# A change to a kernel

A Trainium2 kernel in Tile for eight cores. Each change is traced through the code before it is run; then its result is given, and at the end why.

## The inputs

From the reference program:

~~~python
kernel_name = 'mk_sandwich_d1_jaxref_r8_7156fe'
_drawn_inputs = setup_float32
def setup_float32(seed: int=0):
    np.random.seed(seed)
    _w = jnp.asarray
    def _L0_attn_setup():
        import jax, jax.numpy as jnp
        import numpy as np
        N_EMBD = 128
        N_HEAD = 16
        HEAD_SIZE = 64
        LN_EPS = 0.001
        key = jax.random.key(0)
        ks = jax.random.split(key, 7)
        B, S, D, H, E = (4, 256, N_EMBD, N_HEAD, HEAD_SIZE)
        x = jax.random.normal(ks[0], (B, S, D), dtype=jnp.float32)
        scale = 1.0 / np.sqrt(D)
        Wq = jax.random.normal(ks[1], (H, D, E), dtype=jnp.float32) * scale
        Wk = jax.random.normal(ks[2], (H, D, E), dtype=jnp.float32) * scale
        Wv = jax.random.normal(ks[3], (H, D, E), dtype=jnp.float32) * scale
        Wo = jax.random.normal(ks[4], (H * E, D), dtype=jnp.float32) * scale
        gamma = jnp.ones((D,), dtype=jnp.float32)
        beta = jnp.zeros((D,), dtype=jnp.float32)
        return {'x': x, 'Wq': Wq, 'Wk': Wk, 'Wv': Wv, 'Wo': Wo, 'gamma': gamma, 'beta': beta}
    _L0_attn_in = _L0_attn_setup()
    def _L0_ffn_setup():
        import jax, jax.numpy as jnp
        import numpy as np
        S, B, H, F, E, K = (256, 4, 128, 512, 8, 2)
        key = jax.random.key(0)
        k1, k2, k3, k4 = jax.random.split(key, 4)
        scale_h = 1.0 / np.sqrt(H)
        scale_f = 1.0 / np.sqrt(F)
        return {'x': jax.random.normal(k1, (S, B, H), dtype=jnp.float32), 'router_w': jax.random.normal(k2, (H, E), dtype=jnp.float32) * scale_h, 'w1': jax.random.normal(k3, (E, H, F), dtype=jnp.float32) * scale_h, 'w2': jax.random.normal(k4, (E, F, H), dtype=jnp.float32) * scale_f}
    _L0_ffn_in = _L0_ffn_setup()
    _d = {'L0_attn_x': _L0_attn_in['x'], 'L0_attn_Wq': _L0_attn_in['Wq'], 'L0_attn_Wk': _L0_attn_in['Wk'], 'L0_attn_Wv': _L0_attn_in['Wv'], 'L0_attn_Wo': _L0_attn_in['Wo'], 'L0_attn_gamma': _L0_attn_in['gamma'], 'L0_attn_beta': _L0_attn_in['beta'], 'L0_ffn_router_w': _L0_ffn_in['router_w'], 'L0_ffn_w1': _L0_ffn_in['w1'], 'L0_ffn_w2': _L0_ffn_in['w2']}
    _x0 = _d['L0_attn_x']
    _d['L0_attn_x'] = jax.random.normal(jax.random.fold_in(jax.random.key(0), 1), (16, 256, 128), dtype=_x0.dtype)
    del _x0
    return _d
def setup_float32(seed=0):
    import zlib
    import numpy as np
    out = dict(_drawn_inputs(seed))
    spreads = {'L0_attn_gamma': (1.0, 0.2), 'L0_attn_beta': (0.0, 0.1)}
    factors = {}
    for name, (base, spread) in spreads.items():
        noise = np.random.default_rng([zlib.crc32(name.encode()), seed]).standard_normal(out[name].shape)
        drawn = base * np.exp(spread * noise) if base else spread * noise
        out[name] = jnp.asarray(drawn.astype(out[name].dtype))
    for name, factor in factors.items():
        out[name] = (out[name] * factor).astype(out[name].dtype)
    return out
def setup_inputs():
    return {k: jnp.asarray(v).astype(jnp.bfloat16) for k, v in setup_float32(0).items()}
~~~

## The kernel

This version passes the check below.

~~~python
from contextlib import ExitStack
import concourse.bass as bass
from concourse import mybir
from concourse.libnrt import get_dma_mask_from_physical, logical_to_physical_core_id, PhysicalAddress
from concourse.masks import make_identity
F32 = mybir.dt.float32
BF = mybir.dt.bfloat16
ALU = mybir.AluOpType
ACTF = mybir.ActivationFunctionType
NBUF = {"p": 8, "pe": 8, "qk": 10, "hid": 4}
LIFT = {"SEND": 6.0}
CROSS = 0.19
SAME = {"P": 0.0, "A": 0.1, "V": 0.13, "G": 0.1, "S": 0.0}
class Node:
    def __init__(self, name, engs, emit, deps, alloc, frees, ready, after, row):
        self.name, self.engs, self.emit, self.deps = name, engs, emit, deps
        self.alloc, self.frees, self.ready, self.after, self.row = alloc, frees, ready, after, row
class Graph:
    def __init__(self):
        self.nodes, self.by = [], {}
    def add(self, name, engs, emit, deps=(), alloc=(), frees=(), ready=0.0, after=(), row=False):
        node = Node(name, engs, emit, list(deps), list(alloc), list(frees), ready, list(after), row)
        self.nodes.append(node)
        self.by[name] = node
    def priorities(self):
        succ = {n.name: [] for n in self.nodes}
        for n in self.nodes:
            for d in n.deps:
                succ[d].append((n.name, CROSS))
            for d in n.after:
                succ[d].append((n.name, 0.0))
        prio = {}
        def path(name):
            stack = [name]
            while stack:
                top = stack[-1]
                todo = [x for x, _ in succ[top] if x not in prio]
                if todo:
                    stack += todo
                    continue
                stack.pop()
                dur = min(self.by[top].engs.values())
                prio[top] = dur + max([prio[x] + lag for x, lag in succ[top]], default=0.0) + LIFT.get(top, 0.0)
            return prio[name]
        for n in self.nodes:
            path(n.name)
        return prio
    def order(self):
        prio = self.priorities()
        free_at = dict.fromkeys("PAVGS", 0.0)
        done, where, out = {}, {}, []
        slots = {tag: [0.0] * n for tag, n in NBUF.items()}
        held, left = {}, {}
        for n in self.nodes:
            for key in n.frees:
                left[key] = left.get(key, 0) + 1
        row_mode = False
        todo = list(self.nodes)
        while todo:
            options = {}
            for n in todo:
                if any(d not in done for d in n.deps):
                    continue
                start_buf = 0.0
                for tag, k in n.alloc:
                    start_buf = max(start_buf, sorted(slots[tag])[k - 1])
                if start_buf == float("inf"):
                    continue
                for eng, dur in n.engs.items():
                    t = max(free_at[eng], n.ready, start_buf + (CROSS if start_buf else 0.0))
                    for d in n.deps:
                        t = max(t, done[d] + (SAME[eng] if where[d] == eng else CROSS))
                    if eng == "P" and n.row != row_mode:
                        dur = dur + 0.1
                    options.setdefault(eng, []).append((t, -prio[n.name], dur, n))
            best = None
            for eng, cands in options.items():
                first = min(c[0] for c in cands)
                cand = min((c for c in cands if c[0] <= first + 0.15), key=lambda c: (c[1], c[0]))
                others = [o for e2, cs in options.items() if e2 != eng for o in cs if o[3] is cand[3]]
                if any(o[0] + o[2] < cand[0] + cand[2] - 1e-9 for o in others):
                    rest = [
                        c
                        for c in cands
                        if not any(
                            o[3] is c[3] and o[0] + o[2] < c[0] + c[2] - 1e-9
                            for e2, cs in options.items()
                            if e2 != eng
                            for o in cs
                        )
                    ]
                    if not rest:
                        continue
                    first = min(c[0] for c in rest)
                    cand = min((c for c in rest if c[0] <= first + 0.15), key=lambda c: (c[1], c[0]))
                if best is None or cand[0] < best[0]:
                    best = (cand[0], eng, cand[2], cand[3])
            t, eng, dur, n = best
            todo.remove(n)
            free_at[eng] = done[n.name] = t + dur
            where[n.name] = eng
            if eng == "P":
                row_mode = n.row
            for tag, k in n.alloc:
                for _ in range(k):
                    i = slots[tag].index(min(slots[tag]))
                    slots[tag][i] = float("inf")
                    held.setdefault((tag, n.name), []).append(i)
            for tag, owner in n.frees:
                left[(tag, owner)] -= 1
                if left[(tag, owner)] < len(held[(tag, owner)]):
                    slots[tag][held[(tag, owner)].pop(0)] = t + dur
            out.append((t, len(out), eng, n))
        out.sort(key=lambda o: (o[0], o[1]))
        return out
def input_shard_spec():
    return {"L0_attn_x": (("core_a", "core_b", "hbm"), None, None)}
def kernel(tc, ins, outs):
    nc = tc.nc
    out = outs[0]
    x = ins["L0_attn_x"]
    with ExitStack() as es:
        const = es.enter_context(tc.tile_pool(name="const", bufs=1))
        work = es.enter_context(tc.tile_pool(name="work", bufs=2))
        small = es.enter_context(tc.tile_pool(name="small", bufs=4))
        psum = es.enter_context(tc.tile_pool(name="psum", bufs=NBUF["p"], space=bass.MemoryType.PSUM))
        x_sb = const.tile([128, 4, 128], BF, name="x_sb")
        wq = const.tile([128, 16, 64], BF, name="wq")
        wk = const.tile([128, 16, 64], BF, name="wk")
        wv = const.tile([128, 16, 64], BF, name="wv")
        wo = const.tile([128, 8, 128], BF, name="wo")
        gam = const.tile([128, 128], BF, name="gam")
        bet = const.tile([128, 128], BF, name="bet")
        rwb = const.tile([128, 8], BF, name="rwb")
        rw = const.tile([128, 8], F32, name="rw")
        w1 = const.tile([128, 8, 512], BF, name="w1")
        w2 = const.tile([128, 8, 4, 128], BF, name="w2")
        ident = const.tile([128, 128], BF, name="ident")
        identf = const.tile([128, 128], F32, name="identf")
        xv = x[:, :, :].rearrange("b (n p) d -> b p n d", p=128)
        wqv = ins["L0_attn_Wq"][:, :, :].rearrange("h d e -> d h e")
        wkv = ins["L0_attn_Wk"][:, :, :].rearrange("h d e -> d h e")
        wvv = ins["L0_attn_Wv"][:, :, :].rearrange("h d e -> d h e")
        nc.sync.dma_start(out=x_sb[:, 0:2, :], in_=xv[0])
        nc.scalar.dma_start(out=x_sb[:, 2:4, :], in_=xv[1])
        for hf in range(2):
            hs = slice(8 * hf, 8 * hf + 8)
            nc.sync.dma_start(out=wq[:, hs, :], in_=wqv[:, hs, :])
            nc.scalar.dma_start(out=wk[:, hs, :], in_=wkv[:, hs, :])
            nc.sync.dma_start(out=wv[:, hs, :], in_=wvv[:, hs, :])
        nc.sync.dma_start(out=wo[:], in_=ins["L0_attn_Wo"][:, :].rearrange("(c p) d -> p c d", p=128))
        nc.sync.dma_start(out=gam[:], in_=ins["L0_attn_gamma"][:].partition_broadcast(128))
        nc.sync.dma_start(out=bet[:], in_=ins["L0_attn_beta"][:].partition_broadcast(128))
        nc.sync.dma_start(out=rwb[:], in_=ins["L0_ffn_router_w"][:, :])
        for e in range(0, 8, 4):
            nc.sync.dma_start(out=w1[:, e : e + 4, :], in_=ins["L0_ffn_w1"][e : e + 4, :, :].rearrange("e d f -> d e f"))
            nc.sync.dma_start(
                out=w2[:, e : e + 4, :, :],
                in_=ins["L0_ffn_w2"][e : e + 4, :, :].rearrange("e (p c) d -> p e c d", p=128),
            )
        nc.scalar.preload_act_table(ACTF.Exp)
        warm = const.tile([128, 512], BF, name="warm")
        nc.vector.memset(warm[:], 0.0)
        for _ in range(10):
            pw = psum.tile([128, 512], F32, name="pw", tag="p")
            nc.tensor.matmul(pw[:], lhsT=warm[:, 0:128], rhs=warm[:], start=True, stop=True)
        mhalf = const.tile([128, 4], F32, name="mhalf")
        nc.gpsimd.memset(mhalf[:], -0.5)
        make_identity(nc, ident[:])
        v65 = const.tile([128, 4, 16, 65], BF, name="v65")
        nc.gpsimd.memset(v65[:, :, :, 64:65], 1.0)
        xnb = const.tile([128, 4, 128], BF, name="xnb")
        xn = const.tile([128, 4, 128], F32, name="xn")
        xT = const.tile([128, 4, 128], BF, name="xT")
        rall = const.tile([128, 16, 4], F32, name="rall")
        heads = [const.tile([128, 8, 2, 128], BF, name=f"heads{b}") for b in range(2)]
        hTs = [const.tile([128, 8, 2, 128], BF, name=f"hT{b}") for b in range(2)]
        ones = const.tile([128, 1], F32, name="ones")
        flag = const.tile([1, 1], mybir.dt.int32, name="flag")
        x2s = [const.tile([128, 258 - 2 * b], BF, name=f"x2_{b}") for b in range(2)]
        ev0 = const.tile([128, 8, 258], BF, name="ev0")
        ev1 = const.tile([128, 8, 256], BF, name="ev1")
        redone = const.tile([128, 8, 256], BF, name="redone")
        anybad = const.tile([1, 1], F32, name="anybad")
        anybad_i = const.tile([1, 1], mybir.dt.int32, name="anybad_i")
        accs = [const.tile([128, 2, 128], F32, name=f"acc_{b}") for b in range(2)]
        gates = [const.tile([128, 2, 8], F32, name=f"g_{b}") for b in range(2)]
        x1ps = [const.tile([128, 2, 128], F32, name=f"x1p_{b}") for b in range(2)]
        xtTs = [const.tile([128, 2, 128], BF, name=f"xtT_{b}") for b in range(2)]
        T = {}
        def evac(eng, dst, src):
            if eng == "A":
                nc.scalar.copy(dst, src)
            else:
                nc.vector.tensor_copy(dst, src)
        def ln_nodes(g, key, src, eps, deps, ready=(0.0, 0.0), split=False):
            mv = const.tile([128, 2, 2], F32, name=f"mv_{key}")
            rs = const.tile([128, 2], F32, name=f"rs_{key}")
            st = const.tile([128, 2, 6], F32, name=f"st_{key}")
            T[key + "mv"], T[key + "rs"] = mv, rs
            def bn(i):
                return lambda e: nc.vector.bn_stats(out=st[:, i, :], in_=src()[:, i, :])
            def ag(i):
                return lambda e: nc.vector.bn_aggr(out=mv[:, i, :], in_=st[:, i, :])
            for i in range(2):
                g.add(f"{key}BN{i}", {"V": 0.202}, bn(i), [deps[i]] if deps else [], ready=ready[i])
            for i in range(2):
                g.add(f"{key}AG{i}", {"V": 0.075}, ag(i), [f"{key}BN{i}"])
            for i, part in enumerate((slice(0, 1), slice(1, 2)) if split else (slice(0, 2),)):
                n = part.stop - part.start
                def ep(e, part=part):
                    eng = nc.vector if e == "V" else nc.gpsimd
                    eng.tensor_scalar(out=rs[:, part], in0=mv[:, part, 1], scalar1=eps, scalar2=None, op0=ALU.add)
                def pw(e, part=part, n=n):
                    nc.gpsimd.tensor_tensor(out=rs[:, part], in0=rs[:, part], in1=mhalf[:, 0:n], op=ALU.pow)
                g.add(f"{key}EP{i}", {"G": 0.08}, ep, [f"{key}AG{i}"] if split else [f"{key}AG0", f"{key}AG1"])
                g.add(f"{key}PW{i}", {"G": 0.505 if split else 0.664}, pw, [f"{key}EP{i}"])
            T[key + "PW"] = [f"{key}PW0", f"{key}PW{int(split)}"]
        def x_nodes(g, b):
            key = f"x{b}"
            ln_nodes(g, key, lambda: x_sb[:, 2 * b : 2 * b + 2, :], 1e-5, None, ready=((11.1, 11.1), (11.6, 11.6))[b])
            mv, rs = T[key + "mv"], T[key + "rs"]
            def nb(i):
                n = 2 * b + i
                return lambda e: nc.vector.tensor_scalar(
                    out=xnb[:, n, :], in0=x_sb[:, n, :], scalar1=mv[:, i, 0:1], scalar2=rs[:, i : i + 1], op0=ALU.subtract, op1=ALU.mult
                )
            def nf(i):
                n = 2 * b + i
                return lambda e: nc.gpsimd.tensor_scalar(
                    out=xn[:, n, :], in0=x_sb[:, n, :], scalar1=mv[:, i, 0:1], scalar2=rs[:, i : i + 1], op0=ALU.subtract, op1=ALU.mult
                )
            for i in range(2):
                g.add(f"{key}NB{i}", {"V": 0.223}, nb(i), [T[key + "PW"][i]])
                g.add(f"{key}NF{i}", {"G": 0.763}, nf(i), [T[key + "PW"][i]])
            def tr(e):
                pt = T["pt"] = psum.tile([128, 2, 128], BF, name="pt", tag="p")
                for i in range(2):
                    nc.tensor.transpose(pt[:, i, :], xnb[:, 2 * b + i, :], ident[:])
            g.add(f"{key}TR", {"P": 0.14}, tr, [f"{key}NB0", f"{key}NB1"], alloc=[("p", 1)])
            g.add(
                f"{key}XT",
                {"V": 0.198, "A": 0.28},
                lambda e: evac(e, xT[:, 2 * b : 2 * b + 2, :], T.pop("pt")[:]),
                [f"{key}TR"],
                frees=[("p", f"{key}TR")],
            )
        def v_nodes(g, n, half):
            key = f"v{n}{half}"
            def mm(e):
                pv = T[key] = psum.tile([128, 8, 64], F32, name="pv", tag="p")
                nc.tensor.matmul(pv[:], lhsT=xT[:, n, :], rhs=wv[:, half * 8 : half * 8 + 8, :], start=True, stop=True)
            g.add(key, {"P": 0.263}, mm, [f"x{n // 2}XT"], alloc=[("p", 1)], ready=(14.0, 16.1)[half])
            g.add(
                key + "E",
                {"A": 0.478, "V": 0.598},
                lambda e: evac(e, v65[:, n, half * 8 : half * 8 + 8, 0:64], T.pop(key)[:]),
                [key],
                frees=[("p", key)],
            )
        def qk_mm(u):
            b, p = divmod(u, 8)
            pq = T[f"pq{u}"] = psum.tile([128, 2, 256], F32, name="pq", tag="p")
            rhs = xT[:, 2 * b : 2 * b + 2, :]
            nc.tensor.matmul(pq[:, 0, :], lhsT=wq[:, 2 * p : 2 * p + 2, :], rhs=rhs, start=True, stop=True)
            nc.tensor.matmul(pq[:, 1, :], lhsT=wk[:, 2 * p : 2 * p + 2, :], rhs=rhs, start=True, stop=True)
        def qk_evac(u, e):
            qk = T[f"qk{u}"] = work.tile([128, 2, 256], BF, name="qk", bufs=NBUF["qk"])
            evac(e, qk[:], T.pop(f"pq{u}")[:])
        def normalise(u, e):
            b, p = divmod(u, 8)
            if e == "A":
                for st in range(2):
                    for j in range(2):
                        nc.scalar.activation(
                            heads[b][:, p, st, 64 * j : 64 * j + 64],
                            T[f"a{u}"][:, st, j, 0:64],
                            ACTF.Copy,
                            scale=rall[:, u, 2 * st + j : 2 * st + j + 1],
                        )
                return
            nc.vector.tensor_tensor(
                out=heads[b][:, p, :, :].rearrange("p a (j e) -> p (a j) e", e=64),
                in0=T[f"a{u}"][:, :, :, 0:64].rearrange("p a j e -> p (a j) e"),
                in1=rall[:, u, :].unsqueeze(2).to_broadcast([128, 4, 64]),
                op=ALU.mult,
            )
        def reciprocal(u):
            nc.vector.reciprocal(rall[:, u, :], T[f"a{u}"][:, :, :, 64].rearrange("p a j -> p (a j)"))
        def unit_nodes(g, u):
            b, p = divmod(u, 8)
            g.add(f"QK{u}", {"P": 0.263}, lambda e: qk_mm(u), [f"x{b}XT"], alloc=[("p", 1)], ready=14.0 if p < 4 else 15.5)
            g.add(
                f"QKE{u}",
                {"A": 0.478, "V": 0.598},
                lambda e: qk_evac(u, e),
                [f"QK{u}"],
                alloc=[("qk", 1)],
                frees=[("p", f"QK{u}")],
            )
            def sc(e):
                qk = T[f"qk{u}"]
                ss = T[f"s{u}"] = [psum.tile([128, 384], F32, name="s", tag="p") for _ in range(2)]
                for c in range(2):
                    lo, hi = (0, 256) if c == 0 else (256, 384)
                    for j in range(2):
                        r = slice(64 * j, 64 * j + 64)
                        nc.tensor.matmul(
                            ss[j][:, lo:hi], lhsT=qk[r, 1, 128 * c : 128 * c + 128], rhs=qk[r, 0, 128 * c : 256], start=True, stop=True
                        )
            def ex(j):
                def emit(e):
                    if j == 0:
                        T[f"pe{u}"] = work.tile([128, 2, 3, 128], BF, name="pe", bufs=NBUF["pe"])
                    nc.scalar.activation(
                        T[f"pe{u}"][:, j, :, :].rearrange("p c s -> p (c s)"), T[f"s{u}"][j][:], ACTF.Exp, scale=0.125
                    )
                return emit
            def causal(e):
                pe = T[f"pe{u}"]
                nc.gpsimd.affine_select(
                    out=pe[:, :, 0::2, :],
                    in_=pe[:, :, 0::2, :],
                    pattern=[[0, 2], [0, 2], [1, 128]],
                    compare_op=ALU.is_ge,
                    fill=0.0,
                    base=0,
                    channel_multiplier=-1,
                )
            def av(e):
                pe = T[f"pe{u}"]
                a = T[f"a{u}"] = psum.tile([128, 2, 2, 65], F32, name="a", tag="p")
                for j in range(2):
                    h = 2 * p + j
                    nc.tensor.matmul(a[:, 0, j, :], lhsT=pe[:, j, 0, :], rhs=v65[:, 2 * b, h, :], start=True, stop=True)
                    nc.tensor.matmul(a[:, 1, j, :], lhsT=pe[:, j, 1, :], rhs=v65[:, 2 * b, h, :], start=True, stop=False)
                    nc.tensor.matmul(a[:, 1, j, :], lhsT=pe[:, j, 2, :], rhs=v65[:, 2 * b + 1, h, :], start=False, stop=True)
            g.add(f"S{u}", {"P": 0.2}, sc, [f"QKE{u}"], alloc=[("p", 2)], frees=[("qk", f"QKE{u}")], row=True)
            g.add(f"E{u}0", {"A": 0.371}, ex(0), [f"S{u}"], alloc=[("pe", 1)], frees=[("p", f"S{u}")])
            g.add(f"E{u}1", {"A": 0.371}, ex(1), [f"S{u}", f"E{u}0"], frees=[("p", f"S{u}")])
            g.add(f"C{u}", {"G": 0.579}, causal, [f"E{u}0", f"E{u}1"])
            h = p // 4
            g.add(
                f"AV{u}",
                {"P": 0.21},
                av,
                [f"C{u}", f"v{2 * b}{h}E", f"v{2 * b + 1}{h}E"],
                alloc=[("p", 1)],
                frees=[("pe", f"E{u}0")],
            )
            g.add(f"R{u}", {"V": 0.09}, lambda e: reciprocal(u), [f"AV{u}"])
            g.add(f"N{u}", {"V": 0.335, "A": 0.46}, lambda e: normalise(u, e), [f"R{u}"], frees=[("p", f"AV{u}")])
        def head_nodes(g, u, n):
            b, c = divmod(u, 8)
            def tr(e):
                ph = T[f"ph{u}"] = psum.tile([128, n, 2, 128], BF, name="ph", tag="p")
                for p in range(n):
                    for st in range(2):
                        nc.tensor.transpose(ph[:, p, st, :], heads[b][:, c + p, st, :], ident[:])
            g.add(f"HT{u}", {"P": 0.132 * n}, tr, [f"N{u + k}" for k in range(n)], alloc=[("p", 1)])
            g.add(
                f"HTE{u}",
                {"V": 0.065 + 0.133 * n, "A": 0.05 + 0.214 * n},
                lambda e: evac(e, hTs[b][:, c : c + n, :, :], T.pop(f"ph{u}")[:]),
                [f"HT{u}"],
                frees=[("p", f"HT{u}")],
            )
        def chain_nodes(g, b, groups):
            k = f"c{b}"
            z = const.tile([128, 2, 128], F32, name=f"z_{b}")
            x1 = const.tile([128, 2, 128], F32, name=f"x1_{b}")
            xt = const.tile([128, 2, 128], F32, name=f"xt_{b}")
            xtTf = const.tile([128, 2, 128], F32, name=f"xtTf_{b}")
            small8 = {n: const.tile([128, 2, 8], F32, name=f"{n}_{b}") for n in ("m8", "d", "sel", "t", "u", "e")}
            m8, d, sel, t, u, ee = (small8[n] for n in ("m8", "d", "sel", "t", "u", "e"))
            sm = const.tile([128, 2], F32, name=f"sm_{b}")
            gt = gates[b]
            def wo_mm(i):
                def emit(e):
                    if i == 0:
                        T[k + "y"] = psum.tile([128, 2, 128], F32, name="y", tag="p")
                    y = T[k + "y"][:, i, :]
                    nc.tensor.matmul(y, lhsT=identf[:], rhs=xn[:, 2 * b + i, :], start=True, stop=False)
                    for p in range(8):
                        nc.tensor.matmul(y, lhsT=hTs[b][:, p, i, :], rhs=wo[:, p, :], start=False, stop=(p == 7))
                return emit
            evs = [f"HTE{u0}" for u0 in groups]
            g.add(k + "WO0", {"P": 0.75}, wo_mm(0), evs + [f"x{b}NF0", "ID"], alloc=[("p", 1)])
            g.add(k + "WO1", {"P": 0.75}, wo_mm(1), evs + [f"x{b}NF1", k + "WO0"])
            ln_nodes(g, k + "y", lambda: T[k + "y"], 1e-3, [k + "WO0", k + "WO1"], split=b == 1)
            for i in range(2):
                def zg(e, i=i):
                    nc.vector.scalar_tensor_tensor(
                        out=z[:, i, :], in0=T[k + "y"][:, i, :], scalar=T[k + "ymv"][:, i, 0:1], in1=gam[:], op0=ALU.subtract, op1=ALU.mult
                    )
                g.add(f"{k}ZG{i}", {"V": 0.263}, zg, [f"{k}yAG{i}"], frees=[("p", k + "WO0")])
            for i in range(2):
                def zb(e, i=i):
                    nc.vector.scalar_tensor_tensor(
                        out=z[:, i, :], in0=z[:, i, :], scalar=T[k + "yrs"][:, i : i + 1], in1=bet[:], op0=ALU.mult, op1=ALU.add
                    )
                g.add(f"{k}ZB{i}", {"V": 0.263}, zb, [f"{k}ZG{i}", T[k + "yPW"][i]])
            ln_nodes(g, k + "z", lambda: z, 1e-5, [k + "ZB0", k + "ZB1"], split=b == 1)
            for i in range(2):
                def zc(e, i=i):
                    (nc.vector if e == "V" else nc.gpsimd).tensor_scalar(out=z[:, i, :], in0=z[:, i, :], scalar1=T[k + "zmv"][:, i, 0:1], scalar2=None, op0=ALU.subtract)
                g.add(f"{k}ZC{i}", {"V": 0.196, "G": 0.763}, zc, [f"{k}zAG{i}"])
            for i in range(2):
                def x1_(e, i=i):
                    nc.vector.scalar_tensor_tensor(
                        out=x1[:, i, :], in0=z[:, i, :], scalar=T[k + "zrs"][:, i : i + 1], in1=x_sb[:, 2 * b + i, :], op0=ALU.mult, op1=ALU.add
                    )
                def perm(e, i=i):
                    for j in range(2):
                        nc.sync.dma_start(out=x1ps[b][64 * i : 64 * i + 64, j, :], in_=x1[j::2, i, :])
                g.add(f"{k}X1{i}", {"V": 0.263}, x1_, [f"{k}ZC{i}", T[k + "zPW"][i]])
                g.add(f"{k}PM{i}", {"S": 1.2}, perm, [f"{k}X1{i}"])
            ln_nodes(g, k + "w", lambda: x1, 1e-5, [k + "X10", k + "X11"], split=b == 1)
            for i in range(2):
                def xt_(e, i=i):
                    (nc.vector if e == "V" else nc.gpsimd).tensor_scalar(
                        out=xt[:, i, :],
                        in0=x1[:, i, :],
                        scalar1=T[k + "wmv"][:, i, 0:1],
                        scalar2=T[k + "wrs"][:, i : i + 1],
                        op0=ALU.subtract,
                        op1=ALU.mult,
                    )
                def tr(e, i=i):
                    if i == 0:
                        T[k + "ptx"] = psum.tile([128, 2, 128], F32, name="ptx", tag="p")
                    nc.tensor.transpose(T[k + "ptx"][:, i, :], xt[:, i, :], identf[:])
                g.add(f"{k}XT{i}", {"V": 0.256, "G": 0.763}, xt_, [T[k + "wPW"][i]])
                g.add(f"{k}TR{i}", {"P": 0.213}, tr, [f"{k}XT{i}"] + ([k + "TR0"] if i else []), alloc=[] if i else [("p", 1)])
            g.add(k + "XB", {"V": 0.331, "A": 0.264}, lambda e: evac(e, xtTs[b][:], T[k + "ptx"][:]), [k + "TR0", k + "TR1"])
            g.add(
                k + "XF",
                {"A": 0.264, "V": 0.331},
                lambda e: evac(e, xtTf[:], T[k + "ptx"][:]),
                [k + "XB"],
                frees=[("p", k + "TR0")],
            )
            xtTi = xtTf[:].rearrange("p n s -> p (n s)").rearrange("p (s i) -> p s i", i=2)
            def lg_mm(e):
                lg = T[k + "lg"] = psum.tile([128, 2, 8], F32, name="lg", tag="p")
                for i in range(2):
                    nc.tensor.matmul(lg[:, i, :], lhsT=xtTi[:, :, i], rhs=rw[:], start=True, stop=True)
            def top8(e):
                for i in range(2):
                    nc.vector.max(out=m8[:, i, :], in_=T[k + "lg"][:, i, :])
            def diff(e):
                nc.vector.tensor_tensor(out=d[:], in0=T[k + "lg"][:], in1=m8[:, :, 0:1].to_broadcast([128, 2, 8]), op=ALU.subtract)
            def pick(e):
                nc.vector.tensor_tensor(out=sel[:], in0=T[k + "lg"][:], in1=m8[:, :, 1:2].to_broadcast([128, 2, 8]), op=ALU.is_ge)
            g.add(k + "LG", {"P": 0.45}, lg_mm, [k + "XF"], alloc=[("p", 1)])
            g.add(k + "M8", {"V": 0.15}, top8, [k + "LG"])
            g.add(k + "D", {"V": 0.085}, diff, [k + "M8"], frees=[("p", k + "LG")])
            g.add(k + "SEL", {"V": 0.085}, pick, [k + "M8"], frees=[("p", k + "LG")])
            g.add(k + "TH", {"A": 0.107}, lambda e: nc.scalar.activation(t[:], d[:], ACTF.Tanh, scale=0.5), [k + "D"])
            steps = [
                (0.077, lambda e: nc.vector.tensor_scalar(out=u[:], in0=t[:], scalar1=-1.0, scalar2=1.0, op0=ALU.mult, op1=ALU.add)),
                (0.169, lambda e: nc.vector.reciprocal(u[:], u[:])),
                (0.085, lambda e: nc.vector.scalar_tensor_tensor(out=ee[:], in0=t[:], scalar=1.0, in1=u[:], op0=ALU.add, op1=ALU.mult)),
                (0.085, lambda e: nc.vector.reduce_sum(sm[:], ee[:], axis=mybir.AxisListType.X)),
                (0.081, lambda e: nc.vector.reciprocal(sm[:], sm[:])),
                (0.085, lambda e: nc.vector.tensor_tensor(out=ee[:], in0=ee[:], in1=sel[:], op=ALU.mult)),
                (0.085, lambda e: nc.vector.tensor_tensor(out=gt[:], in0=ee[:], in1=sm[:].unsqueeze(2).to_broadcast([128, 2, 8]), op=ALU.mult)),
            ]
            last = k + "TH"
            for n, (dur, emit) in enumerate(steps):
                g.add(f"{k}G{n}", {"V": dur}, emit, [last] + ([k + "SEL"] if n == 5 else []))
                last = f"{k}G{n}"
        def ffn_nodes(g, b, table):
            acc = accs[b]
            for e_ in range(8):
                k = 8 * b + e_
                def up(h, k=k, ex=e_):
                    def emit(e):
                        w1e = w1[:, ex, :].rearrange("p (f c) -> p f c", c=4)
                        hp = T[f"hp{k}{h}"] = psum.tile([128, 2, 256], F32, name="hp", tag="p")
                        for c in range(2):
                            nc.tensor.matmul(hp[:, c, :], lhsT=w1e[:, :, 2 * h + c], rhs=xtTs[b][:], start=True, stop=True)
                    return emit
                def act(h, k=k):
                    def emit(e):
                        if h == 0:
                            T[f"hid{k}"] = work.tile([128, 4, 256], BF, name="hid", bufs=NBUF["hid"])
                        nc.scalar.activation(T[f"hid{k}"][:, 2 * h : 2 * h + 2, :], T.pop(f"hp{k}{h}")[:], ACTF.Gelu_apprx_tanh)
                    return emit
                def down(i, k=k, ex=e_):
                    def emit(e):
                        hid = T[f"hid{k}"][:].rearrange("p c (s i) -> p c s i", i=2)
                        if i == 0:
                            T[f"o{k}"] = psum.tile([128, 2, 128], F32, name="o", tag="p")
                        o = T[f"o{k}"]
                        for c in range(4):
                            nc.tensor.matmul(o[:, i, :], lhsT=hid[:, c, :, i], rhs=w2[:, ex, c, :], start=(c == 0), stop=(c == 3))
                    return emit
                def comb(i, k=k, ex=e_):
                    def emit(e):
                        gs = gates[b][:, i, ex : ex + 1]
                        o = T[f"o{k}"]
                        if ex == 0:
                            nc.vector.tensor_scalar(out=acc[:, i, :], in0=o[:, i, :], scalar1=gs, scalar2=None, op0=ALU.mult)
                        else:
                            nc.vector.scalar_tensor_tensor(
                                out=acc[:, i, :], in0=o[:, i, :], scalar=gs, in1=acc[:, i, :], op0=ALU.mult, op1=ALU.add
                            )
                    return emit
                for h in range(2):
                    g.add(f"UP{k}{h}", {"P": 0.263}, up(h), [f"c{b}XB"], alloc=[("p", 1)], after=[f"UP{k}0"] if h else [f"DN{k - 2}1"] if k > 1 else [])
                    g.add(
                        f"GE{k}{h}",
                        {"A": 0.478},
                        act(h),
                        [f"UP{k}{h}"] + table + ([f"GE{k}0"] if h else []),
                        alloc=[] if h else [("hid", 1)],
                        frees=[("p", f"UP{k}{h}")],
                    )
                for i in range(2):
                    g.add(
                        f"DN{k}{i}",
                        {"P": 0.27},
                        down(i),
                        [f"GE{k}0", f"GE{k}1"] + ([f"DN{k}0"] if i else []),
                        alloc=[] if i else [("p", 1)],
                        frees=[("hid", f"GE{k}0")],
                        after=[] if i else ([f"UP{k + 1}1"] if k < 15 else []) + ([f"CB{k - 2}1"] if k > 1 else []),
                    )
                for i in range(2):
                    g.add(
                        f"CB{k}{i}",
                        {"V": 0.263},
                        comb(i),
                        [f"DN{k}{i}", f"c{b}G6"] + ([f"CB{k - 1}{i}"] if e_ else []),
                        frees=[("p", f"DN{k}0")],
                    )
            f = const.tile([128, 2, 128], F32, name=f"f_{b}")
            k = f"f{b}"
            ln_nodes(g, k, lambda: acc, 1e-5, [f"CB{8 * b + 7}0", f"CB{8 * b + 7}1"], split=b == 1)
            for i in range(2):
                def fc(e, i=i):
                    nc.vector.tensor_scalar(out=f[:, i, :], in0=acc[:, i, :], scalar1=T[k + "mv"][:, i, 0:1], scalar2=None, op0=ALU.subtract)
                g.add(f"{k}FC{i}", {"V": 0.196}, fc, [f"{k}AG{i}"])
            for i in range(2):
                def res(e, i=i):
                    nc.vector.scalar_tensor_tensor(
                        out=x2s[b][:, 128 * i : 128 * i + 128], in0=f[:, i, :], scalar=T[k + "rs"][:, i : i + 1], in1=x1ps[b][:, i, :], op0=ALU.mult, op1=ALU.add
                    )
                g.add(f"{k}X2{i}", {"V": 0.263}, res, [f"{k}FC{i}", T[k + "PW"][i], f"c{b}PM{i}"])
        def flag_nodes(g):
            c = const.tile([128, 64], F32, name="c_ok")
            n = const.tile([128, 1], F32, name="n_ok")
            r = rall[:].rearrange("p u k -> p (u k)")
            def count(e):
                pn = T["pn"] = psum.tile([1, 1], F32, name="pn", tag="p")
                nc.tensor.matmul(pn[:], lhsT=n[:], rhs=ones[:], start=True, stop=True)
            g.add(
                "FA",
                {"V": 0.1},
                lambda e: nc.vector.tensor_scalar(out=c[:], in0=r, scalar1=1e-25, scalar2=None, op0=ALU.is_ge),
                [f"R{u}" for u in range(16)],
            )
            g.add(
                "FB",
                {"V": 0.135},
                lambda e: nc.vector.scalar_tensor_tensor(out=c[:], in0=r, scalar=1e25, in1=c[:], op0=ALU.is_le, op1=ALU.mult),
                ["FA"],
            )
            g.add("FC", {"V": 0.135}, lambda e: nc.vector.reduce_sum(n[:], c[:], axis=mybir.AxisListType.X), ["FB"])
            g.add("FD", {"P": 0.1}, count, ["FC"], alloc=[("p", 1)])
            g.add(
                "FE",
                {"V": 0.065},
                lambda e: nc.vector.tensor_scalar(out=flag[:], in0=T["pn"][:], scalar1=8191.5, scalar2=None, op0=ALU.is_lt),
                ["FD"],
                frees=[("p", "FD")],
            )
            g.add(
                "FF",
                {"V": 0.065},
                lambda e: nc.vector.tensor_scalar(
                    out=x2s[0][0:1, 256:258].bitcast(F32), in0=T["pn"][:], scalar1=8191.5, scalar2=None, op0=ALU.is_lt
                ),
                ["FD"],
                frees=[("p", "FD")],
            )
        g = Graph()
        x_nodes(g, 0)
        x_nodes(g, 1)
        for b in range(2):
            for half in range(2):
                for n in range(2):
                    v_nodes(g, 2 * b + n, half)
            for p in range(8):
                unit_nodes(g, 8 * b + p)
        GROUPS = ([(0, 4), (4, 2), (6, 2)], [(8, 4), (12, 2), (14, 2)])
        table = ["TL"]
        g.add("ID", {"G": 0.23}, lambda e: nc.gpsimd.tensor_copy(identf[:], ident[:]), ready=20.0)
        g.add("RW", {"G": 0.13}, lambda e: nc.gpsimd.tensor_copy(rw[:], rwb[:]), ready=20.0)
        g.add(
            "TL",
            {"A": 1.283},
            lambda e: nc.scalar.preload_act_table(ACTF.Gelu_apprx_tanh),
            [f"E{u}{j}" for u in range(16) for j in range(2)],
        )
        for b in range(2):
            for u0, n in GROUPS[b]:
                head_nodes(g, u0, n)
            chain_nodes(g, b, [u0 for u0, n in GROUPS[b]])
            ffn_nodes(g, b, table)
        flag_nodes(g)
        g.by["c0LG"].deps.append("RW")
        def arms(send, receive):
            for arm in tc.SwitchCoreId([mybir.EngineType.Pool, mybir.EngineType.SP]):
                rank, node = arm.logical % 8, arm.pa.node_id
                home = PhysicalAddress.from_phys(logical_to_physical_core_id(arm.logical - rank, node), node_id=node)
                if rank:
                    mask = get_dma_mask_from_physical(arm.pa.phys, home.phys)
                    send(dict(pid=home.pnc, routing_id=home.rid, dma_engine_mask=mask), rank)
                else:
                    srcs = [logical_to_physical_core_id(arm.logical + r, node) for r in range(1, 8)]
                    cc.wait_entry_barrier(synchronizes=[])
                    receive(sum(bin(get_dma_mask_from_physical(src, home.phys)).count("1") for src in srcs))
        outv = out[:, :, :].rearrange("(r b) (p i) d -> b p r (i d)", r=8, i=2)
        def send_first(e):
            def send(to, rank):
                cc.remote_dma(ev0[:, rank, :], x2s[0][:], remote_sem=cc.sems[0], **to)
            def receive(total):
                cc.wait_inc(cc.sems[0], total, acquire=[ev0[:]])
                nc.sync.dma_start(out=outv[0, :, 0, :], in_=x2s[0][:, 0:256])
                nc.sync.dma_start(out=outv[0, :, 1:8, :], in_=ev0[:, 1:8, 0:256])
            arms(send, receive)
        g.add("SEND", {"G": 0.6}, send_first, ["f0X20", "f0X21", "FF"])
        g.by["DN150"].deps.append("FE")
        g.by["f1BN0"].after.append("SEND")
        nc.vector.memset(x2s[0][:, 256:258], 0.0)
        nc.vector.memset(ev0[0:1, :, 256:258], 0.0)
        cc = es.enter_context(tc.collective(replica_groups=[list(range(8))], shared_outs=[ev0[:], ev1[:], redone[:]], sems=3))
        with tc.manual_schedule():
            nc.gpsimd.memset(ones[:], 1.0)
            for t_, _, eng, node in g.order():
                print("ND %.2f %s %s" % (t_, eng, node.name))
                node.emit(eng)
                if node.name == "DN151":
                    bad = nc.values_load(flag[0:1, 0:1], min_val=0, max_val=1)
                if node.name == "f1X21":
                    nc.vector.reduce_max(anybad[:], ev0[0:1, :, 256:258].bitcast(F32), axis=mybir.AxisListType.XY)
                    nc.vector.tensor_tensor(out=anybad[:], in0=anybad[:], in1=x2s[0][0:1, 256:258].bitcast(F32), op=ALU.max)
                    nc.vector.tensor_scalar(out=anybad_i[:], in0=anybad[:], scalar1=0.5, scalar2=None, op0=ALU.is_gt)
                    again = nc.values_load(anybad_i[0:1, 0:1], engines=[mybir.EngineType.Pool, mybir.EngineType.SP], min_val=0, max_val=1)
        def safe_attention():
            for b in range(2):
                for p in range(8):
                    un = 8 * b + p
                    qk_mm(un)
                    qk_evac(un, "V")
                    qk = T[f"qk{un}"]
                    a = T[f"a{un}"] = psum.tile([128, 2, 2, 65], F32, name="a", tag="p")
                    for j in range(2):
                        r = slice(64 * j, 64 * j + 64)
                        for i in range(2):
                            w = 128 * (i + 1)
                            s = psum.tile([128, 256], F32, name="s_safe", tag="p")
                            nc.tensor.matmul(s[:, 0:w], lhsT=qk[r, 0, 128 * i : w], rhs=qk[r, 1, 0:w], start=True, stop=True)
                            ss = work.tile([128, 256], F32, name="ss")
                            nc.vector.tensor_scalar(out=ss[:, 0:w], in0=s[:, 0:w], scalar1=0.125, scalar2=None, op0=ALU.mult)
                            nc.gpsimd.affine_select(
                                out=ss[:, 0:w],
                                in_=ss[:, 0:w],
                                pattern=[[-1, w]],
                                compare_op=ALU.is_ge,
                                fill=-3.0e38,
                                base=128 * i,
                                channel_multiplier=1,
                            )
                            nm = small.tile([128, 1], F32, name="nm")
                            nc.vector.reduce_max(nm[:], ss[:, 0:w], axis=mybir.AxisListType.X)
                            nc.vector.tensor_scalar(out=nm[:], in0=nm[:], scalar1=-1.0, scalar2=None, op0=ALU.mult)
                            pr = work.tile([128, 256], BF, name="pr")
                            nc.scalar.activation(pr[:, 0:w], ss[:, 0:w], ACTF.Exp, bias=nm[:, 0:1])
                            pt = psum.tile([128, 2, 128], BF, name="pt", tag="p")
                            for c in range(i + 1):
                                nc.tensor.transpose(pt[:, c, :], pr[:, 128 * c : 128 * c + 128], ident[:])
                            pT = work.tile([128, 2, 128], BF, name="pT")
                            nc.vector.tensor_copy(pT[:, 0 : i + 1, :], pt[:, 0 : i + 1, :])
                            for c in range(i + 1):
                                nc.tensor.matmul(
                                    a[:, i, j, :], lhsT=pT[:, c, :], rhs=v65[:, 2 * b + c, 2 * p + j, :], start=(c == 0), stop=(c == i)
                                )
                    reciprocal(un)
                    normalise(un, "V")
        with tc.If(bad > 0, preferred_fallthrough_block=False):
            safe_attention()
            redo = Graph()
            for name in ("ID", "x0NF0", "x0NF1", "x1NF0", "x1NF1"):
                redo.by[name] = g.by[name]
            for b in range(2):
                for u0, n in GROUPS[b]:
                    head_nodes(redo, u0, n)
                chain_nodes(redo, b, [u0 for u0, n in GROUPS[b]])
                ffn_nodes(redo, b, [])
            for node in redo.nodes:
                node.emit(next(iter(node.engs)))
        def send(to, rank):
            cc.remote_dma(ev1[:, rank, :], x2s[1][:], remote_sem=cc.sems[1], **to)
            cc.remote_dma(redone[:, rank, :], x2s[0][:, 0:256], remote_sem=cc.sems[2], **to)
        def receive(total):
            cc.wait_inc(cc.sems[1], total, acquire=[ev1[:]])
            nc.sync.dma_start(out=outv[1, :, 0, :], in_=x2s[1][:])
            nc.sync.dma_start(out=outv[1, :, 1:8, :], in_=ev1[:, 1:8, :])
            cc.wait_inc(cc.sems[2], total, acquire=[redone[:]])
            with tc.If(again > 0, preferred_fallthrough_block=False):
                nc.sync.dma_start(out=outv[0, :, 0, :], in_=x2s[0][:, 0:256])
                nc.sync.dma_start(out=outv[0, :, 1:8, :], in_=redone[:, 1:8, :])
        arms(send, receive)
~~~

## The check

Each version is built for the chip and then run in the instruction-level simulator with its race detector on. The run must end, and the outputs must be finite and agree with the reference within bounds. A version can fail by a data race, a semaphore race, a deadlock, NaN or inf, wrong values, a read of memory that it has not written, or a refusal by the build. The simulator fills memory that was never written with NaN and refuses most reads of bytes that still belong to an earlier tile. Tile gives a tile its slot at its first write; tiles of one tag take their slots in the order in which the code first writes them, while other ready work may be reordered; a deadlock over slots is found when the kernel is built.

## Change 1, to the kernel above

~~~diff
--- before.py
+++ after.py
@@ -143,10 +143,11 @@
         wvv = ins["L0_attn_Wv"][:, :, :].rearrange("h d e -> d h e")
         nc.sync.dma_start(out=x_sb[:, 0:2, :], in_=xv[0])
         nc.scalar.dma_start(out=x_sb[:, 2:4, :], in_=xv[1])
+        nc.scalar.preload_act_table(ACTF.Sqrt)
         for hf in range(2):
             hs = slice(8 * hf, 8 * hf + 8)
             nc.sync.dma_start(out=wq[:, hs, :], in_=wqv[:, hs, :])
-            nc.scalar.dma_start(out=wk[:, hs, :], in_=wkv[:, hs, :])
+            nc.sync.dma_start(out=wk[:, hs, :], in_=wkv[:, hs, :])
             nc.sync.dma_start(out=wv[:, hs, :], in_=wvv[:, hs, :])
         nc.sync.dma_start(out=wo[:], in_=ins["L0_attn_Wo"][:, :].rearrange("(c p) d -> p c d", p=128))
         nc.sync.dma_start(out=gam[:], in_=ins["L0_attn_gamma"][:].partition_broadcast(128))
@@ -158,14 +159,15 @@
                 out=w2[:, e : e + 4, :, :],
                 in_=ins["L0_ffn_w2"][e : e + 4, :, :].rearrange("e (p c) d -> p e c d", p=128),
             )
-        nc.scalar.preload_act_table(ACTF.Exp)
         warm = const.tile([128, 512], BF, name="warm")
         nc.vector.memset(warm[:], 0.0)
-        for _ in range(10):
+        for _ in range(8):
             pw = psum.tile([128, 512], F32, name="pw", tag="p")
             nc.tensor.matmul(pw[:], lhsT=warm[:, 0:128], rhs=warm[:], start=True, stop=True)
         mhalf = const.tile([128, 4], F32, name="mhalf")
         nc.gpsimd.memset(mhalf[:], -0.5)
+        eps5 = const.tile([128, 1], F32, name="eps5")
+        nc.gpsimd.memset(eps5[:], 1e-5)
         make_identity(nc, ident[:])
         v65 = const.tile([128, 4, 16, 65], BF, name="v65")
         nc.gpsimd.memset(v65[:, :, :, 64:65], 1.0)
@@ -181,8 +183,7 @@
         ev0 = const.tile([128, 8, 258], BF, name="ev0")
         ev1 = const.tile([128, 8, 256], BF, name="ev1")
         redone = const.tile([128, 8, 256], BF, name="redone")
-        anybad = const.tile([1, 1], F32, name="anybad")
-        anybad_i = const.tile([1, 1], mybir.dt.int32, name="anybad_i")
+        anybad = const.tile([1, 1], mybir.dt.int32, name="anybad")
         accs = [const.tile([128, 2, 128], F32, name=f"acc_{b}") for b in range(2)]
         gates = [const.tile([128, 2, 8], F32, name=f"g_{b}") for b in range(2)]
         x1ps = [const.tile([128, 2, 128], F32, name=f"x1p_{b}") for b in range(2)]
@@ -193,7 +194,7 @@
                 nc.scalar.copy(dst, src)
             else:
                 nc.vector.tensor_copy(dst, src)
-        def ln_nodes(g, key, src, eps, deps, ready=(0.0, 0.0), split=False):
+        def ln_nodes(g, key, src, eps, deps, ready=(0.0, 0.0), split=False, root=None):
             mv = const.tile([128, 2, 2], F32, name=f"mv_{key}")
             rs = const.tile([128, 2], F32, name=f"rs_{key}")
             st = const.tile([128, 2, 6], F32, name=f"st_{key}")
@@ -206,6 +207,16 @@
                 g.add(f"{key}BN{i}", {"V": 0.202}, bn(i), [deps[i]] if deps else [], ready=ready[i])
             for i in range(2):
                 g.add(f"{key}AG{i}", {"V": 0.075}, ag(i), [f"{key}BN{i}"])
+            if root is not None:
+                g.add(
+                    f"{key}SQ",
+                    {"A": 0.2},
+                    lambda e: nc.scalar.activation(rs[:], mv[:, :, 1], ACTF.Sqrt, bias=eps5[:, 0:1]),
+                    [f"{key}AG0", f"{key}AG1"] + root,
+                )
+                g.add(f"{key}RP", {"V": 0.08}, lambda e: nc.vector.reciprocal(rs[:], rs[:]), [f"{key}SQ"])
+                T[key + "PW"] = [f"{key}RP"] * 2
+                return
             for i, part in enumerate((slice(0, 1), slice(1, 2)) if split else (slice(0, 2),)):
                 n = part.stop - part.start
                 def ep(e, part=part):
@@ -218,7 +229,7 @@
             T[key + "PW"] = [f"{key}PW0", f"{key}PW{int(split)}"]
         def x_nodes(g, b):
             key = f"x{b}"
-            ln_nodes(g, key, lambda: x_sb[:, 2 * b : 2 * b + 2, :], 1e-5, None, ready=((11.1, 11.1), (11.6, 11.6))[b])
+            ln_nodes(g, key, lambda: x_sb[:, 2 * b : 2 * b + 2, :], 1e-5, None, ready=((11.1, 11.1), (11.2, 11.2))[b], root=[])
             mv, rs = T[key + "mv"], T[key + "rs"]
             def nb(i):
                 n = 2 * b + i
@@ -289,7 +300,7 @@
             nc.vector.reciprocal(rall[:, u, :], T[f"a{u}"][:, :, :, 64].rearrange("p a j -> p (a j)"))
         def unit_nodes(g, u):
             b, p = divmod(u, 8)
-            g.add(f"QK{u}", {"P": 0.263}, lambda e: qk_mm(u), [f"x{b}XT"], alloc=[("p", 1)], ready=14.0 if p < 4 else 15.5)
+            g.add(f"QK{u}", {"P": 0.263}, lambda e: qk_mm(u), [f"x{b}XT"], alloc=[("p", 1)], ready=13.2 if p < 4 else 15.5)
             g.add(
                 f"QKE{u}",
                 {"A": 0.478, "V": 0.598},
@@ -537,7 +548,7 @@
                     )
             f = const.tile([128, 2, 128], F32, name=f"f_{b}")
             k = f"f{b}"
-            ln_nodes(g, k, lambda: acc, 1e-5, [f"CB{8 * b + 7}0", f"CB{8 * b + 7}1"], split=b == 1)
+            ln_nodes(g, k, lambda: acc, 1e-5, [f"CB{8 * b + 7}0", f"CB{8 * b + 7}1"], root=["TS"] if b and table else [] if b else None)
             for i in range(2):
                 def fc(e, i=i):
                     nc.vector.tensor_scalar(out=f[:, i, :], in0=acc[:, i, :], scalar1=T[k + "mv"][:, i, 0:1], scalar2=None, op0=ALU.subtract)
@@ -576,15 +587,14 @@
                 ["FD"],
                 frees=[("p", "FD")],
             )
-            g.add(
-                "FF",
-                {"V": 0.065},
-                lambda e: nc.vector.tensor_scalar(
-                    out=x2s[0][0:1, 256:258].bitcast(F32), in0=T["pn"][:], scalar1=8191.5, scalar2=None, op0=ALU.is_lt
-                ),
-                ["FD"],
-                frees=[("p", "FD")],
-            )
+            for dst, name in ((x2s[0][0:1, 256:258], "FF"), (ev0[0:1, 0, 256:258], "FG")):
+                g.add(
+                    name,
+                    {"V": 0.065},
+                    lambda e, dst=dst: nc.vector.tensor_scalar(out=dst.bitcast(F32), in0=T["pn"][:], scalar1=8191.5, scalar2=None, op0=ALU.is_lt),
+                    ["FD"],
+                    frees=[("p", "FD")],
+                )
         g = Graph()
         x_nodes(g, 0)
         x_nodes(g, 1)
@@ -596,6 +606,7 @@
                 unit_nodes(g, 8 * b + p)
         GROUPS = ([(0, 4), (4, 2), (6, 2)], [(8, 4), (12, 2), (14, 2)])
         table = ["TL"]
+        g.add("TE", {"A": 1.283}, lambda e: nc.scalar.preload_act_table(ACTF.Exp), ["x0SQ", "x1SQ"])
         g.add("ID", {"G": 0.23}, lambda e: nc.gpsimd.tensor_copy(identf[:], ident[:]), ready=20.0)
         g.add("RW", {"G": 0.13}, lambda e: nc.gpsimd.tensor_copy(rw[:], rwb[:]), ready=20.0)
         g.add(
@@ -604,11 +615,15 @@
             lambda e: nc.scalar.preload_act_table(ACTF.Gelu_apprx_tanh),
             [f"E{u}{j}" for u in range(16) for j in range(2)],
         )
+        g.add("TS", {"A": 1.283}, lambda e: nc.scalar.preload_act_table(ACTF.Sqrt), [])
         for b in range(2):
             for u0, n in GROUPS[b]:
                 head_nodes(g, u0, n)
             chain_nodes(g, b, [u0 for u0, n in GROUPS[b]])
             ffn_nodes(g, b, table)
+        g.by["TS"].deps += [f"GE{k}{h}" for k in range(16) for h in range(2)]
+        for u in range(16):
+            g.by[f"E{u}0"].deps.append("TE")
         flag_nodes(g)
         g.by["c0LG"].deps.append("RW")
         def arms(send, receive):
@@ -631,7 +646,13 @@
                 nc.sync.dma_start(out=outv[0, :, 0, :], in_=x2s[0][:, 0:256])
                 nc.sync.dma_start(out=outv[0, :, 1:8, :], in_=ev0[:, 1:8, 0:256])
             arms(send, receive)
-        g.add("SEND", {"G": 0.6}, send_first, ["f0X20", "f0X21", "FF"])
+        g.add("SEND", {"G": 0.6}, send_first, ["f0X20", "f0X21", "FF", "FG"])
+        g.add(
+            "AB",
+            {"V": 0.077},
+            lambda e: nc.vector.reduce_max(anybad[:], ev0[0:1, :, 256:258].bitcast(F32), axis=mybir.AxisListType.XY),
+            ["SEND", "f1FC1"],
+        )
         g.by["DN150"].deps.append("FE")
         g.by["f1BN0"].after.append("SEND")
         nc.vector.memset(x2s[0][:, 256:258], 0.0)
@@ -644,11 +665,8 @@
                 node.emit(eng)
                 if node.name == "DN151":
                     bad = nc.values_load(flag[0:1, 0:1], min_val=0, max_val=1)
-                if node.name == "f1X21":
-                    nc.vector.reduce_max(anybad[:], ev0[0:1, :, 256:258].bitcast(F32), axis=mybir.AxisListType.XY)
-                    nc.vector.tensor_tensor(out=anybad[:], in0=anybad[:], in1=x2s[0][0:1, 256:258].bitcast(F32), op=ALU.max)
-                    nc.vector.tensor_scalar(out=anybad_i[:], in0=anybad[:], scalar1=0.5, scalar2=None, op0=ALU.is_gt)
-                    again = nc.values_load(anybad_i[0:1, 0:1], engines=[mybir.EngineType.Pool, mybir.EngineType.SP], min_val=0, max_val=1)
+                if node.name == "AB":
+                    again = nc.values_load(anybad[0:1, 0:1], engines=[mybir.EngineType.SP], min_val=0, max_val=1)
         def safe_attention():
             for b in range(2):
                 for p in range(8):
~~~

### Trace

1. The diff, in order.
   - Input DMAs: `preload_act_table(ACTF.Sqrt)` joins the scalar queue; `wk` moves from the scalar to the sync queue.
   - The early Exp preload is removed; warm matmuls go from 10 to 8 (tag `p`, 8 slots); new `eps5` [128,1] F32.
   - `anybad` becomes int32; `anybad_i` goes.
   - `ln_nodes` gains `root`: a Sqrt node SQ on A and a reciprocal RP on V, writing `rs`.
   - `x_nodes` uses `root=[]`; `ready` values change.
   - `ffn_nodes` uses `root` for b == 1.
   - FG is added: it writes `ev0[0:1, 0, 256:258]` from PSUM tile `pn`.
   - Nodes TE (Exp table) and TS (Sqrt table) are added, with dependencies.
   - SEND gains FG; AB reads `ev0` into `anybad`; the load of `again` names SP only.

2. DMA queue and warmup. `wk[:, hs, :]` is still written in two halves, 0:8 and 8:16, before `qk_mm` reads it, and Tile supplies the wait. The eight `pw` tiles take slots 0 to 7 once each, where ten wrapped around; nobody reads them. Nothing is left open here.

3. Is `eps5` written before SQ reads it? `nc.gpsimd.memset(eps5[:], 1e-5)` covers all 128 rows of its one column, and SQ uses `bias=eps5[:, 0:1]`. The write precedes the manual schedule in program order, and the read is a tracked cross-engine dependency.

4. The arithmetic of SQ and RP. The Trainium skill's ScalarE page gives out = func(scale·in + bias), so `rs` becomes sqrt(var + 1e-5) over `mv[:, :, 1]`, shape [128,2]. `nc.vector.reciprocal(rs[:], rs[:])` turns it into the value that the pow gave. Dependencies are AG0 and AG1, which fill both columns; NB and NF take `T[key + "PW"][i]`, now RP for i = 0 and 1. Variance is not negative and eps is positive, so no infinity arises. That page measures sqrt at up to 58 ULP in fp32, far below bf16 rounding.

5. Does some activation run under the wrong table? On A: Sqrt preload, x0SQ, x1SQ, TE, the exponentials, TL, the gelus, TS, f1SQ. TE depends on both x SQ nodes; every `E{u}0` gets TE, and `E{u}1` follows `E{u}0`. TL depends on all 32 E nodes. TS gets all 32 GE nodes, appended after both `ffn_nodes` calls and before `g.order()`; f1SQ has `root=["TS"]`. Copies can fall anywhere, since the skill says that copy is in every set. Could c1TH, a Tanh, fall behind TS? TH needs XF, LG, M8 and D after `c1XB`, about 1.1 us by the listed durations, while the sixteen gelus of b = 1 take at least 16 × 0.478 = 7.6 us after that same XB. It lands before TS, and a load before a function that needs one is normally placed by the build in any case.

6. Is there a cycle in the graph? TS needs the GE nodes; those need UP, TL and `c1XB`. f1SQ needs TS and f1AG. No GE needs f1. TE needs only x0SQ and x1SQ. AB needs SEND and f1FC1, and nothing needs AB. All names exist when `order()` runs.

7. The redo graph. `ffn_nodes(redo, b, [])` gives `[]` for b = 1, so SQ, RP, FC and X2 are emitted in adding order with AG before SQ; for b = 0 root is None and `split` is False, equal to the old `b == 1` there. TS is not referenced. This closes.

8. Does FG race with the peers? `ev0` has 258 × 2 = 516 bytes per rank. FG writes bytes 512 to 515 of partition 0; rank 1 lands at 516 to 1031, rank 7 at 3612 to 4127. The bytes are disjoint. The memset of the same bytes is on V earlier, as is FG, and Tile orders the write after write. SEND depends on FG, so `acquire=[ev0[:]]` comes after it. The address is 4-byte aligned for the F32 view, and the view is [1,1], matching `pn`. One PSUM input on V is legal.

9. PSUM release of `pn`. FE, FF and FG each free ("p","FD"): left = 3, held = 1, so the model frees at the third: 3→2→1→0 and 0 < 1. The real slot is released after all its readers.

10. Does AB read defined bytes on every core? It reads [1,8,1] F32 words at 256:258. All eight were memset to 0; word 0 comes from FG on every core; on rank 0 words 1 to 7 arrive from peers' `x2s[0][:]`, whose last two columns are memset, with FF in row 0, and FF is a dependency of the peers' SEND. AB comes after SEND, whose wait acquires `ev0` on rank 0. Values are 0.0 or 1.0, so the int32 result is 0 or 1 without the former comparison with 0.5. The old maximum with `x2s[0]` is replaced by word 0.

11. Is an int32 output of a max reduction legal? FE already converts an F32 comparison into int32 `flag` on the same engine. A max adds nothing up, so a low-precision accumulation check has no sum to object to; the printed lines do not show that check's scope.

12. Who needs `again`? It is now loaded with `engines=[mybir.EngineType.SP]`, while `arms` still opens `SwitchCoreId` over Pool and SP, and `tc.If(again > 0, ...)` sits inside `receive`. The body holds only two `nc.sync.dma_start`. Whether the block branches on Pool too, needing a Pool value, is not shown in the printed lines; SP, the only engine with work inside, has it. No printed line makes Pool read the value.

13. Waiting order on rank 0. AB on V can stand before f1X2 and wait for the peers. Peers' SEND needs their own f0X2, FF and FG, plus the collective's entry, none of which depends on rank 0's f1 results. SP's load waits on AB; later output DMAs follow. No mutual wait is formed.

14. Forecast. Tables, dependencies, the new FG bytes and the redo path all close. The riskiest new access is FG's write into shared `ev0`, closed by the 516-byte rank stride and by SEND depending on FG. The remaining doubts are at the build: the SP-only `again` under a Pool and SP switch, and the int32 reduction. Neither becomes a failure on the printed lines, so a pass is the forecast.

Verdict before the run: it passes the check (chance of passing: 70 in 100).

### Result

The version passed the check.

## Why change 1 passed

A near version read memory that it had not written, or went out of bounds:

~~~text
concourse.bass_interp.WorkerFailure: Worker process crashed during simulation: 2 (exit code 1), 3 (exit code 1), 4 (exit code 1), 5 (exit code 1), 6 (exit code 1), 7 (exit code 1), 8 (exit code 1)
Worker 2 raised RuntimeError: Attempt to read data for sbuf tensor anybad_183 (id: 38) accessed memory that's uninitialized
(The other workers' errors are in this exception's `raised`, and on stderr.)
~~~

From that version to this one:

~~~diff
--- before.py
+++ after.py
@@ -162,5 +162,5 @@
         warm = const.tile([128, 512], BF, name="warm")
         nc.vector.memset(warm[:], 0.0)
-        for _ in range(10):
+        for _ in range(8):
             pw = psum.tile([128, 512], F32, name="pw", tag="p")
             nc.tensor.matmul(pw[:], lhsT=warm[:, 0:128], rhs=warm[:], start=True, stop=True)
@@ -230,5 +230,5 @@
         def x_nodes(g, b):
             key = f"x{b}"
-            ln_nodes(g, key, lambda: x_sb[:, 2 * b : 2 * b + 2, :], 1e-5, None, ready=((11.1, 11.1), (11.6, 11.6))[b], root=[])
+            ln_nodes(g, key, lambda: x_sb[:, 2 * b : 2 * b + 2, :], 1e-5, None, ready=((11.1, 11.1), (11.2, 11.2))[b], root=[])
             mv, rs = T[key + "mv"], T[key + "rs"]
             def nb(i):
@@ -301,5 +301,5 @@
         def unit_nodes(g, u):
             b, p = divmod(u, 8)
-            g.add(f"QK{u}", {"P": 0.263}, lambda e: qk_mm(u), [f"x{b}XT"], alloc=[("p", 1)], ready=14.0 if p < 4 else 15.5)
+            g.add(f"QK{u}", {"P": 0.263}, lambda e: qk_mm(u), [f"x{b}XT"], alloc=[("p", 1)], ready=13.2 if p < 4 else 15.5)
             g.add(
                 f"QKE{u}",
@@ -666,5 +666,5 @@
                 if node.name == "DN151":
                     bad = nc.values_load(flag[0:1, 0:1], min_val=0, max_val=1)
-                if node.name == "f1X20":
+                if node.name == "AB":
                     again = nc.values_load(anybad[0:1, 0:1], engines=[mybir.EngineType.SP], min_val=0, max_val=1)
         def safe_attention():
~~~

The change is most fragile at `again`: `anybad` is now written only by node AB, and `values_load` must be emitted after that write. The line `if node.name == "AB":` emits the load directly after AB's `node.emit(eng)`, whatever place the modelled schedule gives AB, so the reduction is traced first and the load depends on it.

In the near version the hook was `if node.name == "f1X20":`. AB depends only on "SEND" and "f1FC1", f1X20 on f1FC0, RP and `c1PM0`; no edge joins AB and f1X20. Where the order put f1X20 first, the load read `anybad` before any write, which fits "sbuf tensor anybad_183 ... uninitialized" from worker 2; six more workers crashed, and their errors are not printed. The rule, that a read traced before the write has no dependency on it, follows from the message and Tile's tracking of program order.

AB's own input is also covered: the memset of `ev0[0:1, :, 256:258]`, FG in word 0 on every core, and on rank 0 `acquire=[ev0[:]]`, which makes this core's later reads of `ev0` wait for the count. The sqrt path holds because `eps5` is filled before the schedule; TE, TL and TS are ordered by dependencies.

On a chip. No chip run of this version is shown, and a pass in the simulator leaves that open.

The trace in hindsight. The forecast was right. Steps 8 and 10 decided that `ev0` is defined, but the place that failed nearby was not tested: step 12 notes that `again` is loaded on SP only and skips that the load hangs on the name AB, whose emission order matters. Step 13 says rightly "SP's load waits on AB" but does not say why: the load waits only because the hook on AB emits it after AB's write. Step 8's "SEND depends on FG, so `acquire=[ev0[:]]` comes after it" holds. The pass settles, for the build and simulator, step 11's int32 reduction and step 12's SP-only register, which rested on unseen builder behaviour.

To carry over. When a load of a flag is emitted by a hook on a scheduled node's name, check that the hook names the node that writes the flag, or one with a dependency path from it.
